# A change to a kernel

A Trainium2 kernel in raw Bass. Each change is traced through the code before it is run; then its result is given, and at the end why.

## The inputs

The reference program's inputs, by name, type and shape:

~~~text
L0_attn_x: float32 [8, 512, 128]
L0_attn_Q_w: float32 [16, 128, 64]
L0_attn_Q_b: float32 [16, 64]
L0_attn_K_w: float32 [16, 128, 64]
L0_attn_K_b: float32 [16, 64]
L0_attn_V_w: float32 [16, 128, 64]
L0_attn_V_b: float32 [16, 64]
L0_attn_O_w: float32 [16, 64, 128]
L0_attn_O_b: float32 [128]
L0_ffn_Wg: float32 [4, 128, 4]
L0_ffn_bg: float32 [4, 4]
L0_ffn_W1: float32 [4, 128, 512]
L0_ffn_b1: float32 [4, 512]
L0_ffn_W2: float32 [4, 512, 128]
L0_ffn_b2: float32 [4, 128]
L0_c: float32 [8, 128]
L0_wmod: float32 [128, 768]
~~~

## The kernel

This version passes the check below. Parts that the changes do not touch are left out, as marked.

~~~python
from contextlib import ExitStack
import concourse.bass as bass
from concourse import mybir
from concourse.alu_op_type import AluOpType as ALU
ACT = mybir.ActivationFunctionType
F32 = mybir.dt.float32
F32R = mybir.dt.float32r
AX_X = mybir.AxisListType.X
P = 128
EPS = 1e-5
NEG = -1.0e30
BIG = 3.0e38
def adaln_block(nc, ins, out):
    x_d, qw_d, qb_d, kw_d, kb_d, vw_d, vb_d, ow_d, ob_d, wg_d, bg_d, w1_d, b1_d, w2_d, b2_d, c_d, wmod_d = ins
    B, S, D = x_d.shape
    H, _, DH = qw_d.shape
    R, _, E = wg_d.shape
    F = w1_d.shape[2]
    TILES = S // P
    PAIRS = H // 2
    FC = F // P
    SCALE = float(DH) ** -0.5
    assert D == P and DH == 64 and S == 512 and TILES == 4 and H == 16 and E == 4
    P_OFF = [P * (i * (i + 1) // 2) for i in range(TILES + 1)]
    P_COLS = P_OFF[TILES]
# ... lines 26 to 29 left out
    BLOCKS = 2 * MOVED * P
# ... lines 31 to 33 left out
        [("q", 4, 0), ("k", 4, 0), ("v", 5, 0)],
        [("q", 5, 0), ("k", 5, 0), ("v", 6, 0)],
        [("q", 6, 0), ("k", 6, 0), ("v", 7, 0)],
        [("q", 7, 0), ("k", 7, 0)],
        [("q", 0, 1), ("k", 0, 1), ("v", 0, 1), ("v", 1, 1)],
        [("q", 1, 1), ("k", 1, 1), ("v", 2, 1)],
    ]
# ... lines 41 to 50 stand in the diff
    PLACE = {0: (0, 3 * P), 1: (5, 0), 2: (0, 0), 3: (2, 0)}
    def there(b):
        return not isinstance(b, int) or 0 <= b < B
    with ExitStack() as whole:
        def sb(ctx, name, shape, dt=F32):
            return ctx.enter_context(nc.sbuf_tensor(name, shape, dt))
        def sem(name):
            return whole.enter_context(nc.semaphore(name))
# ... lines 59 to 64 left out
        biasT = sb(whole, "biasT", [P, 48])
# ... lines 66 to 70 left out
        QB, KB, B1, B2, OB = 0, PAIRS, 2 * PAIRS, 2 * PAIRS + NB1, 2 * PAIRS + NB1 + E
        VB = OB + 1
        NROWS = VB + PAIRS
        earlier = sb(whole, "earlier", [P, E, E])
        ps = [whole.enter_context(nc.psum_tensor(f"bank{i}", [P, 512], F32)) for i in range(8)]
        dve_waited = sem("dve_waited")
# ... lines 77 to 85 left out
        w_hi = {"wo": sb(whole, "wo_hi", [P, H * DH], F32R)}
        w_lo = {"wo": sb(whole, "wo_lo", [P, H * DH], F32R)}
        norm2 = sb(whole, "norm2", [P, TILES * D])
        gated = sb(whole, "gated", [P, S])
        att = [sb(whole, f"att{i}", [P, S]) for i in range(2)]
# ... lines 91 to 97 left out
        with ExitStack() as ctx:
            for n in ("wq", "wk", "wv"):
                w_hi[n] = sb(ctx, n + "_hi", [P, H * DH], F32R)
                w_lo[n] = sb(ctx, n + "_lo", [P, H * DH], F32R)
            v_sb = [sb(ctx, f"v_sb{i}", [P, TILES, H // 2 * DH]) for i in range(2)]
            prob = sb(ctx, "prob", [P, 4, P_COLS])
# ... lines 104 to 106 left out
            blocks = sb(ctx, "blocks", [P, BLOCKS])
            q_sb = [sb(ctx, f"q_sb{i}", [P, S]) for i in range(2)]
            k_sb = [sb(ctx, f"k_sb{i}", [P, S]) for i in range(2)]
            h_f = gated
            h_hi = sb(ctx, "h_hi", [P, S], F32R)
            h_lo = sb(ctx, "h_lo", [P, S], F32R)
            norm1 = sb(ctx, "norm1", [P, TILES * D])
            mask = sb(ctx, "mask", [P, S])
# ... lines 115 to 120 stand in the diff
            rstd1 = sb(ctx, "rstd1", [P, TILES])
            raw = {n: prob[:, i, 0:H * DH] for i, n in enumerate(w_names)}
            wmod_raw = cur_all[:, 0:6 * D]
            c_sb = cur_all[0:B, 1024:1024 + D]
            c_act = cur_all[0:B, 1152:1152 + D]
            c_tanh = cur_all[0:B, 1280:1280 + D]
            siluT = cur_all[:, 1408:1408 + B]
            rows = cur_all[0:NROWS, 1536:1536 + P]
# ... lines 129 to 143 left out
        sp_waited = sem("sp_waited")
        blocks_in = sem("blocks_in")
        blocks_dram = nc.dram_tensor("prob_blocks", (2, P, BLOCKS), F32, kind="Internal").ap()
        pe_item = {n: sem("pe_" + n) for n in ("q", "k", "v", "h", "h2")}
        pe_s = sem("pe_s")
        pe_t = sem("pe_t")
        pe_pv = sem("pe_pv")
        pe_o = sem("pe_o")
        pe_yt = sem("pe_yt")
# ... lines 153 to 160 stand in the diff
        dve_y = sem("dve_y")
        dve_x1 = sem("dve_x1")
        dve_bn1 = sem("dve_bn1")
        dve_bn2 = sem("dve_bn2")
        dve_ve1 = sem("dve_ve1")
        dve_ve2 = sem("dve_ve2")
# ... lines 167 to 173 stand in the diff
        pool_rstd2 = sem("pool_rstd2")
        def after(eng, s, n):
            if not isinstance(n, int) or n > 0:
                eng.wait_ge(s, n)
        def nth(kind, index, b):
            per_row = {"q": PAIRS, "k": PAIRS, "v": 2 * TILES, "h": 1, "h2": 1}[kind]
            return b * per_row + index + 1
        def items(b, s, part):
            return [(kind, index, b + rel) for kind, index, rel in ITEMS[s] if there(b + rel) and (kind == "v") == (part == 1)]
        def bank_of(kind, index):
            return {"q": 0, "k": 1, "v": 3 if index == 1 else 2, "h": 3, "h2": 3}[kind]
        def scored(b, s):
            return (b, s + 1) if s + 1 < PAIRS else (b + 1, 0)
        def weighted(b, s):
            return (b, s - 1) if s else (b - 1, PAIRS - 1)
# ... lines 189 to 193 left out
        def tile_count(b, pair, i, h):
            return (b * PAIRS + pair) * 8 + TILE_ORDER.index(i) * 2 + h
# ... lines 196 to 237 left out
        act_cur = sem("act_cur")
# ... lines 239 to 251 left out
        cw_dram = nc.dram_tensor("expert_weights", (ROWS, E, S), F32, kind="Internal").ap()
# ... lines 253 to 270 left out
        def _(sp):
            sp.dma_start(c_sb, c_d).then_inc(ld_c, 16)
            xv = x_d.rearrange("b (t p) d -> p (b t) d", p=P)
            xs = x_sb[:, :].rearrange("p (n d) -> p n d", d=D)
            sp.dma_start(xs[:, 0:TILES, :], xv[:, 0:TILES, :]).then_inc(ld_x[0], 16)
            def load_weights(n, d):
                sp.dma_start(raw[n].rearrange("p (h d) -> p h d", d=DH), d.rearrange("h m d -> m h d")).then_inc(ld_w[n], 16)
            load_weights("wq", qw_d)
            load_weights("wk", kw_d)
            sp.dma_start(rows[QB:QB + PAIRS, :], qb_d.rearrange("(n two) d -> n (two d)", two=2)).then_inc(ld_bias, 16)
            sp.dma_start(rows[KB:KB + PAIRS, :], kb_d.rearrange("(n two) d -> n (two d)", two=2)).then_inc(ld_bias, 16)
            sp.dma_start(rows[B1:B1 + NB1, :], b1_d.rearrange("e (c f) -> (e c) f", f=P)).then_inc(ld_bias, 16)
            sp.dma_start(rows[B2:B2 + E, :], b2_d).then_inc(ld_bias, 16)
            sp.dma_start(rows[OB:OB + 1, :], ob_d.rearrange("(a m) -> a m", a=1)).then_inc(ld_bias, 16)
            sp.dma_start(rows[VB:VB + PAIRS, :], vb_d.rearrange("(n two) d -> n (two d)", two=2)).then_inc(ld_bias, 16)
            load_weights("wv", vw_d)
            sp.dma_start(raw["wo"].rearrange("p (n m) -> p n m", m=D),
                         ow_d.rearrange("(n two) d m -> (two d) n m", two=2)).then_inc(ld_w["wo"], 16)
            sp.dma_start(xs[:, TILES:, :], xv[:, TILES:, :]).then_inc(ld_x[1], 16)
            def load_experts(s):
                if s == 0:
                    sp.dma_start(w1_raw[:, :].rearrange("p (e f) -> p e f", e=E), w1_d.rearrange("e h f -> h e f")).then_inc(ld_ffn, 16)
                if s == 1:
                    sp.dma_start(w2_raw[:, :].rearrange("p (e c h) -> p e c h", e=E, c=FC),
                                 w2_d.rearrange("e (c p) h -> p e c h", p=P)).then_inc(ld_ffn, 16)
                if s == 2:
                    sp.dma_start(wg_sb[:, :].rearrange("p (r e) -> p r e", r=R), wg_d.rearrange("r h e -> h r e")).then_inc(ld_ffn, 16)
                if s == 3:
                    for t in range(TILES):
                        sp.dma_start(bg_sb[:, :, t, :], bg_d.partition_broadcast(P)).then_inc(ld_ffn, 16)
            def blocks_step(b, s):
                sp.wait_ge(dve_blocks, (b * PAIRS + s) * 2 + 2)
# ... lines 303 to 314 stand in the diff
            with sp.Fori(1, B) as b:
                for s in range(PAIRS):
                    blocks_step(b, s)
            out_v = out.rearrange("b (t p) d -> b p t d", p=P)
            def spread(k, q):
                sp.wait_ge(dve_gate, (q * ROWS + k) * GATE + GATE)
                for g in range(TILES):
                    sp.dma_start(cw_dram[k].rearrange("e (g t x) -> g t e x", g=TILES, x=32)[g],
                                 cwT[k][32 * g:32 * g + TILES * E, :]).then_inc(cw_out, 16)
                sp.wait_ge(cw_out, (q * ROWS + k) * (16 * TILES) + 16 * TILES)
                for e in range(E):
                    sp.dma_start(cwb[k][:, e, :], cw_dram[k, e].partition_broadcast(P)).then_inc(cw_in[k][e], 16)
            def store(k, pb):
                row = pb * ROWS + k
                sp.wait_ge(dve_res, row + 1)
                sp.dma_start(out_v[bass.ds(row, 1)].rearrange("b p t d -> p (b t) d"),
# ... lines 331 to 338 left out
            loops(sp, body)
            for half in range(2):
                sp.wait_ge(dve_res, B + half)
                sp.dma_start(out_v[B - 1, :, 2 * half:2 * half + 2, :],
                             x_sb[:, (B - 1) * S + half * HALF:(B - 1) * S + (half + 1) * HALF].rearrange("p (t d) -> p t d", d=D)
                             ).then_inc(stored, 16)
            sp.wait_ge(stored, 16 * (B + 1))
        @block.tensor
        def _(pe):
# ... lines 348 to 359 left out
            def bank_read(bank, b, s):
                row, pair = scored(b, s)
                if there(row):
                    after(pe, dve_min, tile_count(row, pair, 0 if bank < 2 else 3, bank % 2) + 1)
            def item(b, s, kind, index, row):
                bank_read(bank_of(kind, index), b, s)
                bank = ps[bank_of(kind, index)]
                if kind in ("q", "k", "v") and index == 0 and isinstance(row, int) and row == 0:
                    pe.wait_ge(pool_wlo if kind == "v" else dve_wlo, 2 if kind == "k" else 1)
                if kind in ("q", "k"):
                    if kind == "q" and index == 0:
                        pe.wait_ge(pool_hlo, row + 1)
                    w = slice(index * P, (index + 1) * P)
                    name = "w" + kind
                    three(bank[:, :], w_hi[name][:, w], w_lo[name][:, w], h_hi[:, :], h_lo[:, :]).then_inc(pe_item[kind], 1)
                if kind == "v":
                    half, t = divmod(index, TILES)
                    tok, cols = slice(t * P, (t + 1) * P), slice(half * 512, (half + 1) * 512)
                    three(bank[:, :], h_hi[:, tok], h_lo[:, tok], w_hi["wv"][:, cols], w_lo["wv"][:, cols]).then_inc(pe_item[kind], 1)
            def scores(b, s, i):
# ... lines 380 to 386 stand in the diff
                    late = [index + rel * 2 * TILES for kind, index, rel in ITEMS[s - 1] if kind == "v"]
                    if late:
                        after(pe, act_item["v"], nth("v", late[-1], b - 1 if s == 0 else b))
                    if s == 5:
                        after(pe, dve_item["h2"], b)
                    if s == 6 and there(b + 1):
                        after(pe, dve_item["h"], b + 2)
                tok, keys = slice(i * P, (i + 1) * P), slice(0, (i + 1) * P)
                bank, col = PLACE[i]
                for h in range(2):
                    half = slice(DH * h, DH * (h + 1))
                    nc.tensor.matmul(ps[bank + h][:, col:col + (i + 1) * P], q_sb[pair % 2][half, tok], k_sb[pair % 2][half, keys],
# ... lines 399 to 403 left out
                start = (2 * pair + h) % 4 * PT_COLS + PT_OFF[j] - PT_OFF[2]
                return pt[:, start:start + S - j * P]
            def values(b, s):
                row, pair = weighted(b, s)
                if pair % (PAIRS // 2) == 0:
                    after(pe, act_item["v"], nth("v", TILES * (pair * 2 // PAIRS) + TILES - 1, row))
# ... lines 410 to 416 stand in the diff
                for j in range(TILES):
                    for h in range(2):
                        head = pair * 2 + h
                        v = slice(head % (H // 2) * DH, (head % (H // 2) + 1) * DH)
                        last = nc.tensor.matmul(ps[4][h * DH:(h + 1) * DH, j * P:S], v_sb[head * 2 // H][:, j, v],
                                                weights_of(pair, h, j),
                                                start=(j == 0), stop=(j == TILES - 1))
# ... lines 424 to 431 stand in the diff
                    after(pe, dve_pt, b * PAIRS + s)
                for z, (h, i, j) in enumerate(TURNED[4 * g:4 * g + 4]):
                    col = P_OFF[i] + j * P
                    last = nc.tensor.transpose(ps[4 + g][:, z * P:(z + 1) * P], prob[:, (2 * s + h) % 4, col:col + P], ident[:, :])
                last.then_inc(pe_t, 1)
            def project(b, pair):
                after(pe, pool_alo, b * PAIRS + pair + 1)
# ... lines 439 to 442 left out
                w = slice(pair * D, (pair + 1) * D)
                three(ps[7][:, :], w_hi["wo"][:, w], w_lo["wo"][:, w], att_hi[pair % 2][:, :], att_lo[pair % 2][:, :],
                      start=(pair == 0), stop=(pair == PAIRS - 1)).then_inc(pe_o, 1)
            def turn_gated(row):
                after(pe, dve_y, row + 1)
                for t in range(TILES):
                    tok = slice(t * P, (t + 1) * P)
                    last = nc.tensor.transpose(ps[7][:, tok], gated[:, tok], ident[:, :])
                last.then_inc(pe_yt, 1)
            def turn_normal(kind, row, bank):
                after(pe, dve_norm1 if kind == "h" else dve_norm2, row + 1)
                src = norm1 if kind == "h" else norm2
                for t in range(TILES):
                    tok = slice(t * P, (t + 1) * P)
                    last = nc.tensor.transpose(bank[:, tok], src[:, tok], ident[:, :])
                last.then_inc(pe_item[kind], 1)
            def step(b, s):
                for part, i in ORDER["pe"]:
                    if part == "scores" and there(scored(b, s)[0]):
                        scores(b, s, i)
                    if part == "turn" and there(b):
                        if s == 2 and i == 0 and there(b - 1):
                            turn_gated(b - 1)
                        turn(b, s, i)
                    if part == "values" and there(weighted(b, s)[0]):
                        values(b, s)
                    if part == "items":
                        for what in items(b, s, i):
                            item(b, s, *what)
                    if part == "project" and there(projected(b, s)[0]):
                        project(*projected(b, s))
                    if (part, i, s) == ("rows", 0, 4) and there(b - 1):
                        bank_read(3, b, s)
                        turn_normal("h2", b - 1, ps[3])
                    if (part, i, s) == ("rows", 1, 5) and there(b + 1):
# ... lines 478 to 481 left out
            nc.tensor.transpose(ps[4][:, 0:NROWS], rows, ident[0:NROWS, 0:NROWS]).then_inc(su_pe, 1)
# ... lines 483 to 501 left out
            def hidden(n, q):
                k, e = divmod(n, E)
                if isinstance(q, int) and q == 0 and k == 0:
                    pe.wait_ge(dve_clo, 1)
                    if e in ACT_SPLITS:
                        pe.wait_ge(ffn_dve_wlo, ACT_SPLITS.index(e) + 1)
                    else:
                        pe.wait_ge(ffn_pool_wlo, 2 * POOL_SPLITS.index(e) + 1)
                for c in range(FC):
                    after(pe, dve_lo, q * (UNITS * FC) + (n - 1) * FC + c + 1)
                    w = slice(c * P, (c + 1) * P)
# ... lines 513 to 515 left out
            def expert(n, q):
                e = n % E
                after(pe, dve_share, q * UNITS + n - 1)
                if isinstance(q, int) and q == 0 and n < E:
                    if e in ACT_SPLITS:
                        pe.wait_ge(ffn_dve_wlo, len(ACT_SPLITS) + ACT_SPLITS.index(e) + 1)
                    else:
                        pe.wait_ge(ffn_pool_wlo, 2 * POOL_SPLITS.index(e) + 2)
# ... lines 524 to 530 left out
            def finish(k, pb):
                pe.wait_ge(dve_fin, pb * ROWS + k + 1)
                after(pe, dve_res, pb * ROWS + k)
                for t in range(TILES):
                    tok = slice(t * P, (t + 1) * P)
                    last = nc.tensor.transpose(ps[7][:, tok], fin[k][:, tok], ident[:, :])
                last.then_inc(pe_fin, 1)
            def body(pb, r, q, first, last):
                opening = first and not there(pb - 1)
# ... lines 540 to 546 stand in the diff
                    if last and n == LAST:
                        finish(0, pb)
                    if n == E - 1:
                        gate(1, r, q)
                    if n == LAST and not final:
                        gate(0, 0 if last else r + 1, q + 1)
                    hidden(n, q)
# ... lines 554 to 561 left out
                    if opening and n == 4:
                        turn_normal("h2", B - 1, ps[7])
# ... lines 564 to 568 left out
            for half in range(2):
                y, cols = ps[5 + half][:, 0:HALF], slice(half * HALF, (half + 1) * HALF)
# ... lines 571 to 576 left out
            for half in range(2):
                pe.wait_ge(dve_fin, B + half)
                for t in range(2):
                    tok = slice((2 * half + t) * P, (2 * half + t + 1) * P)
# ... lines 581 to 583 left out
        def _(act):
# ... lines 585 to 587 left out
            def split(name):
                act.wait_ge(ld_w[name], 16)
                nc.scalar.copy(w_hi[name][:, :], raw[name]).then_inc(su_whi, 1)
            split("wq")
            split("wk")
            def item(kind, index, row):
                bank = ps[bank_of(kind, index)]
                if kind == "q":
# ... lines 596 to 601 stand in the diff
                    nc.scalar.copy(v_sb[half][:, t, :], bank[:, :]).then_inc(act_item["v"], 1)
            def normed(row):
                act.wait_ge(dve_item["h"], row + 1)
                nc.scalar.copy(h_hi[:, :], h_f[:, :]).then_inc(act_item["h"], 1)
            def exps(b, pair, i):
                w = slice(P_OFF[i], P_OFF[i + 1])
                for h in range(2):
                    head = 2 * pair + h
                    after(act, dve_min, tile_count(b, pair, i, h) + 1)
                    if isinstance(b, int) and b == 0 and pair < 2 and i == TILE_ORDER[0]:
# ... lines 612 to 622 stand in the diff
            def step(b, s):
                for part, i in ORDER["act"]:
                    if part == "scores" and there(scored(b, s)[0]):
                        exps(*scored(b, s), i)
                    if part == "rows" and s == H_SLOT and there(b + 1):
# ... lines 628 to 635 stand in the diff
            normed(0)
            split("wv")
            split("wo")
            act.wait_ge(su_dve, 7)
            for s in (6, 7):
                step(-1, s)
            for s in range(PAIRS):
# ... lines 643 to 656 left out
            def gelu(n, q, c):
                act.wait_ge(pe_hid, q * (UNITS * FC) + n * FC + c + 1)
                b1 = B1 + (n % E) * FC + c
                nc.scalar.activation(ps[c][:, :], ps[c][:, :], ACT.Gelu_apprx_tanh,
                                     bias=biasT[:, b1:b1 + 1]).then_inc(act_hid, 1)
# ... lines 662 to 667 left out
            def load(k, pb):
                if there(pb - 1):
                    act.wait_ge(dve_fin, (pb - 1) * ROWS + k + 1)
                else:
                    act.wait_ge(dve_item["h2"], k + 1)
                act.sem_inc(act_waited, 1)
                nc.scalar.copy(cur[k][:, :], cur_all[:, bass.ds((pb * ROWS + k) * S, S)]).then_inc(act_cur, 1)
            def bring(k, pb):
                act.wait_ge(pool_clo, pb * (R * ROWS) if k else (pb - 1) * (R * ROWS) + 1)
                act.sem_inc(act_waited, 1)
                nc.scalar.copy(upcoming[:, :], cur_all[:, bass.ds((pb * ROWS + k) * S, S)]).then_inc(act_next, 1)
            def body(pb, r, q, first, last):
                for n in range(UNITS):
# ... lines 681 to 689 left out
                    high(n, q, 3)
                    if first and n == 0 and there(pb - 1):
                        bring(1, pb)
                    if last and n == 4 and not isinstance(pb, int):
                        bring(0, pb + 1)
                    if first and n == 2 and there(pb - 1):
                        load(1, pb)
                    if last and n == 6 and not isinstance(pb, int):
                        load(0, pb + 1)
            load(0, 0)
            nc.scalar.copy(cur_hi[0][:, :], cur_all[:, 0:S]).then_inc(act_chi, 1)
            act.wait_ge(ld_ffn, 16 * (3 + TILES))
            for e in ACT_SPLITS:
                nc.scalar.copy(w1_hi[:, e, :], w1_raw[:, e * F:(e + 1) * F]).then_inc(ffn_act_whi, 1)
            for e in ACT_SPLITS:
                w = slice(e * FC * D, (e + 1) * FC * D)
                nc.scalar.copy(w2_hi[:, e, :, :], w2_raw[:, w].rearrange("p (c d) -> p c d", d=D)).then_inc(ffn_act_whi, 1)
            load(1, 0)
            loops(act, body)
        @block.vector
# ... lines 710 to 719 stand in the diff
                nc.vector.tensor_scalar(h_f[:, :], ps[bank_of("h", 0)][:, :], modT[:, 1, bass.ds(row, 1)], modT[:, 0, bass.ds(row, 1)],
                                        ALU.mult, ALU.add).then_inc(dve_item["h"], 1)
            def minima(b, pair, i):
                w = (i + 1) * P
                bank, col = PLACE[i]
                for h in range(2):
                    after(dve, pe_s, tile_count(b, pair, 0 if i == 2 else i, h) + 1)
                    dve.sem_inc(dve_waited, 1)
                    nc.vector.tensor_tensor_reduce(neg_s[i][:, h, :], ps[bank + h][:, col:col + w], mask[:, S - w:S],
                                                   -SCALE, BIG, ALU.add, ALU.min, negmax[:, h, i:i + 1]).then_inc(dve_min, 1)
            def turned(b, s, g):
                after(dve, pe_t, (b * PAIRS + s) * 2 + g + 1)
                dve.sem_inc(dve_waited, 1)
# ... lines 733 to 739 stand in the diff
                turned_to = blocks[:, :].rearrange("p (j h t x) -> p h t j x", j=4, h=2, t=MOVED)
                for i in TILE_ORDER[2 * n:2 * n + 2]:
                    keys = min(2, i + 1)
                    last = nc.vector.transpose(turned_to[:, :, i:i + 3 * keys - 2:3, :, :],
                                               prob[:, 2 * s % 4:2 * s % 4 + 2, P_OFF[i]:P_OFF[i] + keys * P]
                                               .rearrange("p h (t j x) -> p h t j x", t=keys, j=4))
                last.then_inc(dve_blocks, 1)
            def inverse(b, pair, n):
# ... lines 748 to 753 stand in the diff
                for t in range(TILES):
                    last = nc.vector.bn_stats(stats[:, t, :], x_sb[:, bass.ds(row * S + t * D, D)])
                last.then_inc(s_bn, 1)
                after(dve, s_bn, row * 2 + 1)
                dve.sem_inc(dve_waited, 1)
                for t in range(TILES):
# ... lines 760 to 762 left out
                nc.vector.tensor_scalar(ve[:, :], mv[:, :, 1], EPS, None, ALU.add).then_inc(s_ve, 1)
            def normalise(row, norm, mv, rstd, s_rstd, s_norm):
                after(dve, s_rstd, row + 1)
                for t in range(TILES):
                    last = nc.vector.tensor_scalar(norm[:, t * D:(t + 1) * D], x_sb[:, bass.ds(row * S + t * D, D)],
                                                   mv[:, t, 0:1], rstd[:, t:t + 1], ALU.subtract, ALU.mult)
                last.then_inc(s_norm, 1)
            def gate_attention(row):
                after(dve, pe_o, (row + 1) * PAIRS)
                nc.vector.tensor_scalar(gated[:, :], ps[7][:, :], biasT[:, OB:OB + 1], modT[:, 2, bass.ds(row, 1)],
                                        ALU.add, ALU.mult).then_inc(dve_y, 1)
            def add_attention(row):
                after(dve, pe_yt, row + 1)
                xr = x_sb[:, bass.ds(row * S, S)]
                nc.vector.tensor_tensor(xr, ps[7][:, :], xr, ALU.add).then_inc(dve_x1, 1)
            def modulate2(row, bank):
                after(dve, pe_item["h2"], row + 1)
                nc.vector.tensor_scalar(cur_all[:, bass.ds(row * S, S)], bank[:, :], modT[:, 4, bass.ds(row, 1)],
                                        modT[:, 3, bass.ds(row, 1)], ALU.mult, ALU.add).then_inc(dve_item["h2"], 1)
            def rows_(b, s, i):
# ... lines 783 to 791 left out
                if (s, i) == (4, 1) and there(b - 1):
                    normalise(b - 1, norm2, mv2, rstd2, pool_rstd2, dve_norm2)
                if (s, i) == (4, 1) and there(b + 1):
                    normalise(b + 1, norm1, mv1, rstd1, pool_rstd1, dve_norm1)
# ... lines 796 to 799 left out
            def step(b, s):
                for part, i in ORDER["dve"]:
                    if part == "scores" and there(scored(b, s)[0]):
                        minima(*scored(b, s), i)
                    if part == "turn" and there(b):
                        turned(b, s, i)
                    if part == "blocks" and there(b):
# ... lines 807 to 816 stand in the diff
            nc.vector.tensor_scalar(siluT, ps[2][:, 128:128 + B], 0.5, None, ALU.mult).then_inc(su_dve, 1)
            dve.wait_ge(ld_x[0], 16)
            rows_(-1, 3, 0)
            rows_(-1, 4, 1)
            dve.wait_ge(su_pe, 2)
            nc.vector.tensor_copy(modT[:, :, :], ps[5][:, 0:6 * B].rearrange("p (j b) -> p j b", b=B)).then_inc(su_dve, 1)
# ... lines 823 to 826 left out
            nc.vector.tensor_scalar(ga_pos_v, g, 0.0, 2.0, ALU.is_ge, ALU.mult)
            nc.vector.tensor_scalar(ga_neg_v, g, -1.0, None, ALU.mult)
            nc.vector.tensor_scalar(modT[:, 1:5:3, :], modT[:, 1:5:3, :], 1.0, None, ALU.add).then_inc(su_dve, 1)
# ... lines 830 to 833 left out
            nc.vector.scalar_tensor_tensor(out=g, in0=ga_neg_v, scalar=0.25, in1=ga_pos_v, op0=ALU.max, op1=ALU.mult).then_inc(su_dve, 1)
# ... lines 835 to 840 left out
            nc.vector.tensor_copy(biasT[:, 0:NROWS], ps[4][:, 0:NROWS]).then_inc(su_dve, 1)
# ... lines 842 to 860 left out
            def gates(k, r, q, part):
# ... lines 862 to 864 left out
                if part == 0:
                    dve.wait_ge(pe_gate, q * ROWS + k + 1)
                    for g in range(TILES):
                        rows = slice(32 * g, 32 * g + 32)
                        last = nc.vector.transpose(turned_logit[rows, :, :].rearrange("p t x -> p (t x)"), ps[6][rows, P * g:P * g + P])
                    last.then_inc(dve_gate, 1)
                if part == 1:
                    dve.wait_ge(dve_gate, base + 1)
                    nc.vector.tensor_tensor(logit[:, :, :], turned_logit[:, :, 0:E], turned_logit[:, :, E:2 * E], ALU.add).then_inc(dve_gate, 1)
                if part == 2:
                    dve.wait_ge(dve_gate, base + 2)
                    nc.vector.tensor_tensor(logit[:, :, :], logit[:, :, :],
                                            bg_sb[:, bass.ds(r, 1), :, :].rearrange("p r t e -> p (r t) e"), ALU.add).then_inc(dve_gate, 1)
# ... lines 878 to 880 left out
                if part == 3:
                    dve.wait_ge(dve_gate, base + 5)
                    nc.vector.tensor_tensor(eq[:, :, :, :], eq[:, :, :, :],
                                            earlier[:, :, :].unsqueeze(1).to_broadcast([P, TILES, E, E]), ALU.mult).then_inc(dve_gate, 1)
                    dve.wait_ge(dve_gate, base + 6)
                    nc.vector.tensor_tensor(gt[:, :, :, :], gt[:, :, :, :], eq[:, :, :, :], ALU.add).then_inc(dve_gate, 1)
                if part == 4:
                    dve.wait_ge(dve_gate, base + 7)
                    nc.vector.tensor_reduce(rank[:, :, :], gt[:, :, :, :], AX_X, ALU.add).then_inc(dve_gate, 1)
                    dve.wait_ge(dve_gate, base + 8)
                    nc.vector.tensor_scalar(chosen[:, :, :], rank[:, :, :], 2.0, 0.5, ALU.is_lt, ALU.mult).then_inc(dve_gate, 1)
                if part == 5:
                    dve.wait_ge(dve_gate, base + 9)
                    nc.vector.tensor_tensor(picked[:, :, :], logit[:, :, :], chosen[:, :, :], ALU.mult).then_inc(dve_gate, 1)
                    dve.wait_ge(dve_gate, base + 10)
                    nc.vector.tensor_reduce(pair_sum[:, :], picked[:, :, :], AX_X, ALU.add).then_inc(dve_gate, 1)
                    dve.wait_ge(dve_gate, base + 11)
                    nc.vector.scalar_tensor_tensor(out=gap[:, :, :], in0=pair_sum[:, :].unsqueeze(2).to_broadcast([P, TILES, E]),
                                                   scalar=-1.0, in1=logit[:, :, :], op0=ALU.mult, op1=ALU.add).then_inc(dve_gate, 1)
            def weights(n, q):
                dve.wait_ge(act_tanh, q * ROWS + n // E + 1)
                done = q * ROWS + n // E
                nc.vector.scalar_tensor_tensor(out=cw2[:, 0:TILES * E].rearrange("p (t e) -> p t e", e=E), in0=th[:, :, :],
                                               scalar=1.0, in1=chosen[:, :, :], op0=ALU.add, op1=ALU.mult).then_inc(dve_gate, 1)
# ... lines 905 to 911 left out
            def shares(n, q):
# ... lines 913 to 916 left out
                nc.vector.scalar_tensor_tensor(out=share[n % 2][:, :], in0=ps[4 + n % 2][:, :], scalar=biasT[:, B2 + e:B2 + e + 1],
                                               in1=cwb[n // E][:, e, :], op0=ALU.add, op1=ALU.mult).then_inc(dve_share, 1)
            def finish(k, pb):
                dve.wait_ge(pool_cur, (pb * R + R - 1) * UNITS + (k + 1) * E)
                nc.vector.tensor_scalar(fin[k][:, :], cur[k][:, :], modT[:, 5, bass.ds(pb * ROWS + k, 1)], None,
                                        ALU.mult).then_inc(dve_fin, 1)
            def result(k, pb):
                dve.wait_ge(pe_fin, pb * ROWS + k + 1)
                xr = x_sb[:, bass.ds((pb * ROWS + k) * S, S)]
                nc.vector.tensor_tensor(xr, ps[7][:, :], xr, ALU.add).then_inc(dve_res, 1)
# ... lines 927 to 939 left out
            def body(pb, r, q, first, last):
                opening = first and not there(pb - 1)
                final = last and isinstance(pb, int)
                for n in range(UNITS):
# ... lines 944 to 985 left out
                    if opening and n == 3:
                        normalise(B - 1, norm2, mv2, rstd2, pool_rstd2, dve_norm2)
                    if opening and n == 5:
                        modulate2(B - 1, ps[7])
            dve.wait_ge(pe_pv, B * PAIRS)
# ... lines 991 to 996 left out
            def split_second_weights():
                for i, e in enumerate(ACT_SPLITS):
                    dve.wait_ge(ffn_act_whi, len(ACT_SPLITS) + i + 1)
                    w = slice(e * FC * D, (e + 1) * FC * D)
# ... lines 1001 to 1004 left out
            nc.vector.memset(cw2[:, :], 0.0).then_inc(dve_waited, 1)
# ... lines 1006 to 1011 left out
            nc.vector.tensor_scalar(fin[1][:, :], cur[1][:, :], scale, None, ALU.mult).then_inc(dve_last, 1)
            for half in range(2):
                cols = slice(half * HALF, (half + 1) * HALF)
                dve.wait_ge(pe_y, added + 1 + half)
                nc.vector.scalar_tensor_tensor(out=share[1][:, cols], in0=ps[5 + half][:, 0:HALF], scalar=biasT[:, B2 + E - 1:B2 + E],
                                               in1=cwb[1][:, E - 1, cols], op0=ALU.add, op1=ALU.mult).then_inc(dve_share, 1)
                dve.wait_ge(dve_last, 1)
                dve.wait_ge(dve_share, added + 1 + half)
                nc.vector.scalar_tensor_tensor(out=fin[1][:, cols], in0=share[1][:, cols], scalar=scale, in1=fin[1][:, cols],
                                               op0=ALU.mult, op1=ALU.add).then_inc(dve_fin, 1)
            for half in range(2):
                dve.wait_ge(pe_fin, B + half)
                xr = x_sb[:, (B - 1) * S + half * HALF:(B - 1) * S + (half + 1) * HALF]
                nc.vector.tensor_tensor(xr, ps[7 if half == 0 else 4][:, 0:HALF], xr, ALU.add).then_inc(dve_res, 1)
        @block.gpsimd
        def _(pool):
# ... lines 1028 to 1034 left out
            nc.gpsimd.affine_select(out=tri, in_=tri, compare_op=ALU.is_ge, fill=NEG, base=0,
                                    pattern=[[-1, P]], channel_multiplier=1).then_inc(su_const, 1)
            nc.gpsimd.memset(wg_all[:, :, :].bitcast(F32), 0.0).then_inc(pool_wg, 1)
            nc.gpsimd.memset(earlier[:, :, :], 1.0).then_inc(f_const, 1)
            pool.wait_ge(f_const, 1)
            nc.gpsimd.affine_select(out=earlier[:, :, :], in_=earlier[:, :, :], compare_op=ALU.is_gt, fill=0.0, base=0,
                                    pattern=[[1, E], [-1, E]], channel_multiplier=0).then_inc(f_const, 1)
# ... lines 1042 to 1059 stand in the diff
                nc.gpsimd.tensor_tensor(att_lo[pair % 2][:, :], att[pair % 2][:, :], att_hi[pair % 2][:, :].bitcast(F32),
                                        ALU.subtract).then_inc(pool_alo, 1)
            def root1(row):
                after(pool, dve_ve1, row + 1)
                nc.gpsimd.tensor_tensor(rstd1[:, :], ve1[:, :], minus_half[:, :], ALU.pow).then_inc(pool_rstd1, 1)
            def low(row):
                pool.wait_ge(act_item["h"], row + 1)
                nc.gpsimd.tensor_tensor(h_lo[:, :], h_f[:, :], h_hi[:, :].bitcast(F32), ALU.subtract).then_inc(pool_hlo, 1)
            def step(b, s):
                for part, i in ORDER["pool"]:
                    if part == "split":
# ... lines 1071 to 1078 stand in the diff
                        root1(b + 1)
                    if (part, i, s) == ("rows", 1, H_SLOT) and there(b + 1):
                        low(b + 1)
            root1(0)
            low(0)
            for n, name in enumerate(("wv", "wo")):
                pool.wait_ge(su_whi, n + 3)
# ... lines 1086 to 1096 left out
            def split_cur(k, q, src):
                pool.sem_inc(pool_waited, 1)
                nc.gpsimd.tensor_scalar(cur_hi[k][:, :], src, 1.0, 1.0, ALU.mult, ALU.mult).then_inc(pool_chi, 1)
                pool.wait_ge(pool_chi, q * ROWS + k)
                nc.gpsimd.tensor_tensor(cur_lo[k][:, :], src, cur_hi[k][:, :].bitcast(F32), ALU.subtract).then_inc(pool_clo, 1)
            def add(n, q):
# ... lines 1103 to 1105 left out
                nc.gpsimd.tensor_tensor(cur[k][:, :], cur[k][:, :], share[n % 2][:, :], ALU.add).then_inc(pool_cur, 1)
# ... lines 1107 to 1113 left out
            def body(pb, r, q, first, last):
                for n in range(UNITS):
                    if n >= 2:
                        if first and n % E == 2:
                            pool.wait_ge(act_cur, pb * ROWS + n // E + 1)
                        add(n - 2, q)
                    elif not (first and not there(pb - 1)):
                        add(n + UNITS - 2, q - 1)
# ... lines 1122 to 1125 left out
                    if n == 5 and not (last and isinstance(pb, int)):
                        pool.wait_ge(pe_gate, q * ROWS + 2)
                        pool.sem_inc(pool_waited, 1)
# ... lines 1129 to 1135 left out
            def split_weights(raw, hi, lo, count):
                nc.gpsimd.tensor_scalar(hi, raw, 1.0, 1.0, ALU.mult, ALU.mult).then_inc(ffn_pool_whi, 1)
# ... lines 1138 to 1143 left out
            pool.wait_ge(dve_item["h2"], 2)
            split_cur(1, 0, cur_all[:, S:2 * S])
            pool.wait_ge(ld_ffn, 16 * (3 + TILES))
            for i, e in enumerate(POOL_SPLITS):
                w = slice(e * F, (e + 1) * F)
# ... lines 1149 to 1152 left out
            add(UNITS - 2, PAIRED * R - 1)
_INS = ["L0_attn_x", "L0_attn_Q_w", "L0_attn_Q_b", "L0_attn_K_w", "L0_attn_K_b", "L0_attn_V_w", "L0_attn_V_b", "L0_attn_O_w",
        "L0_attn_O_b", "L0_ffn_Wg", "L0_ffn_bg", "L0_ffn_W1", "L0_ffn_b1", "L0_ffn_W2", "L0_ffn_b2", "L0_c", "L0_wmod"]
def kernel(**inputs):
# ... lines 1157 to 1161 left out
    for name in _INS:
        a = np.ascontiguousarray(inputs[name])
        arrays["in_" + name] = a
        args.append(nc.dram_tensor("in_" + name, a.shape, mybir.dt.from_np(a.dtype), kind="ExternalInput").ap())
    out = nc.dram_tensor("out_x", inputs["L0_attn_x"].shape, F32, kind="ExternalOutput").ap()
# ... lines 1167 to 1169 left out
~~~

## The check

Each version is built for the chip and then run in the instruction-level simulator with its race detector on. The run must end, and the outputs must be finite and agree with the reference within bounds. A version can fail by a data race, a semaphore race, a deadlock, NaN or inf, wrong values, a read of memory that it has not written, or a refusal by the build. The simulator fills memory that was never written with NaN and refuses most reads of bytes that still belong to an earlier tile.

## Change 1, to the kernel above

~~~diff
--- before.py
+++ after.py
@@ -41,10 +41,10 @@
     ORDER = {
         "pe": [("scores", 1), ("scores", 2), ("scores", 0), ("scores", 3), ("turn", 0), ("turn", 1),
                ("items", 0), ("project", 0), ("rows", 1), ("items", 1), ("values", 0), ("rows", 0)],
-        "act": [("scores", 1), ("scores", 2), ("scores", 0), ("turn", 0), ("items", 0), ("scores", 3), ("items", 1), ("values", 0), ("rows", 0)],
-        "dve": [("rows", 0), ("scores", 1), ("scores", 2), ("scores", 0), ("blocks", 0), ("scores", 3), ("rows", 4), ("blocks", 1), ("rows", 1),
-                ("inverse", 0), ("items", 0), ("turn", 1), ("inverse", 1), ("rows", 2), ("rows", 3)],
-        "pool": [("rows", 0), ("split", 0), ("inverse", 0), ("inverse", 1), ("rows", 1)],
+        "act": [("scores", 1), ("scores", 2), ("scores", 0), ("turn", 0), ("items", 0), ("scores", 3), ("items", 1), ("rows", 0)],
+        "dve": [("blocks", 0), ("blocks", 1), ("rows", 0), ("scores", 1), ("scores", 2), ("scores", 0), ("scores", 3), ("rows", 4), ("rows", 1),
+                ("inverse", 0), ("turn", 1), ("values", 0), ("inverse", 1), ("rows", 2), ("rows", 3)],
+        "pool": [("rows", 0), ("split", 0), ("rows", 1)],
     }
     TILE_ORDER = (1, 2, 0, 3)
     H_SLOT = 5
@@ -115,6 +115,7 @@
             negmax = sb(ctx, "negmax", [P, 2, TILES])
             sums = sb(ctx, "sums", [P, 4, TILES])
             rinv = sb(ctx, "rinv", [P, 4, TILES])
+            rinvb = sb(ctx, "rinvb", [P, 2, S])
             bn1 = sb(ctx, "bn1", [P, TILES, 6])
             mv1 = sb(ctx, "mv1", [P, TILES, 2])
             ve1 = sb(ctx, "ve1", [P, TILES])
@@ -153,8 +154,7 @@
         act_item = {n: sem("act_" + n) for n in ("q", "k", "v", "h")}
         act_exp = sem("act_exp")
         act_pt = sem("act_pt")
-        act_att = sem("act_att")
-        dve_item = {n: sem("dve_" + n) for n in ("q", "k", "v", "h", "h2")}
+        dve_item = {n: sem("dve_" + n) for n in ("h", "h2")}
         dve_min = sem("dve_min")
         dve_pt = sem("dve_pt")
         dve_rinv = sem("dve_rinv")
@@ -167,7 +167,11 @@
         dve_norm1 = sem("dve_norm1")
         dve_norm2 = sem("dve_norm2")
         pool_hlo = sem("pool_hlo")
-        pool_prob = sem("pool_prob")
+        dve_att = sem("dve_att")
+        rinv_out = sem("rinv_out")
+        rinv_in = sem("rinv_in")
+        rinv_dram = nc.dram_tensor("inverse_sums", (2, 2, TILES, P), F32, kind="Internal").ap()
+        pool_att = sem("pool_att")
         pool_ahi = sem("pool_ahi")
         pool_alo = sem("pool_alo")
         pool_rstd1 = sem("pool_rstd1")
@@ -303,12 +307,24 @@
                 sp.sem_inc(sp_waited, 1)
                 after(sp, blocks_in, (b * PAIRS + s - 1) * 64)
                 sp.dma_start(blocks_dram[s % 2], blocks[:, :]).then_inc(blocks_out, 16)
+                sp.wait_ge(dve_rinv, (b * PAIRS + s) * 2 + 2)
+                sp.sem_inc(sp_waited, 1)
+                after(sp, rinv_in, (b * PAIRS + s - 1) * 32)
+                heads = slice(2 * s % 4, 2 * s % 4 + 2)
+                sp.dma_start(rinv_dram[s % 2].rearrange("h t p -> p (h t)"),
+                             rinv[:, heads, :].rearrange("p h t -> p (h t)"), allow_slow_non_contiguous=True).then_inc(rinv_out, 16)
                 sp.wait_ge(blocks_out, (b * PAIRS + s) * 16 + 16)
                 sp.sem_inc(sp_waited, 1)
                 after(sp, pe_pv, b * PAIRS + s - 1)
                 for j in range(4):
                     sp.dma_start(pt0[32 * j:32 * j + 32, s % 2, :, :],
                                  blocks_dram[s % 2].rearrange("(i a) (j x) -> j a i x", i=4, j=4)[j]).then_inc(blocks_in, 16)
+                sp.wait_ge(rinv_out, (b * PAIRS + s) * 16 + 16)
+                sp.sem_inc(sp_waited, 1)
+                after(sp, dve_att, b * PAIRS + s - 1)
+                for h in range(2):
+                    sp.dma_start(rinvb[DH * h:DH * (h + 1), s % 2, :],
+                                 rinv_dram[s % 2, h].rearrange("t p -> (t p)").partition_broadcast(DH)).then_inc(rinv_in, 16)
             for s in range(PAIRS):
                 blocks_step(0, s)
                 load_experts(s)
@@ -380,7 +396,7 @@
                 row, pair = scored(b, s)
                 if i == 1:
                     after(pe, act_item["q"], nth("q", pair, row))
-                    after(pe, dve_item["k"], nth("k", pair, row))
+                    after(pe, act_item["k"], nth("k", pair, row))
                     if there(b):
                         after(pe, dve_pt, b * PAIRS + s)
                 if i == 3:
@@ -410,7 +426,7 @@
                 if there(b):
                     after(pe, act_pt, b * PAIRS + s + 1)
                 else:
-                    after(pe, act_att, row * PAIRS + pair)
+                    after(pe, dve_att, row * PAIRS + pair)
                     after(pe, act_pt, row * PAIRS + pair + 1)
                 after(pe, dve_pt, row * PAIRS + pair + 1)
                 after(pe, blocks_in, (row * PAIRS + pair) * 64 + 64)
@@ -424,8 +440,8 @@
                 last.then_inc(pe_pv, 1)
             def turn(b, s, g):
                 if g == 0:
-                    after(pe, pool_prob, (b * PAIRS + s) * 2 + 2)
-                    after(pe, act_att, b * PAIRS + s - 1)
+                    after(pe, act_exp, (b * PAIRS + s) * 8 + 8)
+                    after(pe, dve_att, b * PAIRS + s - 1)
                 elif there(scored(b, s)[0]):
                     after(pe, dve_min, tile_count(*scored(b, s), 1, g - 1) + 1)
                 else:
@@ -540,7 +556,7 @@
                 final = last and isinstance(pb, int)
                 for n in range(UNITS):
                     if opening and n == 0:
-                        pe.wait_ge(act_att, B * PAIRS)
+                        pe.wait_ge(dve_att, B * PAIRS)
                         gate(0, r, q)
                     if first and n == 3 and there(pb - 1):
                         finish(1, pb - 1)
@@ -596,6 +612,10 @@
                     act.wait_ge(pe_item["q"], nth("q", index, row))
                     nc.scalar.activation(q_sb[index % 2][:, :], bank[:, :], ACT.Identity,
                                          bias=biasT[:, QB + index:QB + index + 1]).then_inc(act_item["q"], 1)
+                if kind == "k":
+                    act.wait_ge(pe_item["k"], nth("k", index, row))
+                    nc.scalar.activation(k_sb[index % 2][:, :], bank[:, :], ACT.Identity,
+                                         bias=biasT[:, KB + index:KB + index + 1]).then_inc(act_item["k"], 1)
                 if kind == "v":
                     half, t = divmod(index, TILES)
                     act.wait_ge(pe_item["v"], nth("v", index, row))
@@ -612,11 +632,6 @@
                         act.wait_ge(dve_wlo if pair == 0 else pool_wlo, h + 1)
                     nc.scalar.activation(prob[:, head % 4, w], neg_s[i][:, h, :], ACT.Exp, scale=-1.0,
                                          bias=negmax[:, h, i:i + 1], accum_out=sums[:, head % 4, i:i + 1]).then_inc(act_exp, 1)
-            def attended(b, pair):
-                after(act, pe_pv, b * PAIRS + pair + 1)
-                after(act, pool_alo, b * PAIRS + pair - 1)
-                nc.scalar.activation(att[pair % 2][:, :], ps[4][:, :], ACT.Identity,
-                                     bias=biasT[:, VB + pair:VB + pair + 1]).then_inc(act_att, 1)
             def turned(b, s):
                 after(act, pe_t, (b * PAIRS + s) * 2 + 1)
                 nc.scalar.copy(pt_place(s, 0), ps[4][:, :]).then_inc(act_pt, 1)
@@ -628,8 +643,6 @@
                         normed(b + 1)
                     if part == "turn" and there(b):
                         turned(b, s)
-                    if part == "values" and there(weighted(b, s)[0]):
-                        attended(*weighted(b, s))
                     if part == "items":
                         for what in items(b, s, i):
                             item(*what)
@@ -710,10 +723,14 @@
         def _(dve):
             dve.wait_ge(su_tanh, 1)
             nc.vector.scalar_tensor_tensor(out=c_act, in0=c_tanh, scalar=1.0, in1=c_sb, op0=ALU.add, op1=ALU.mult).then_inc(su_dve, 1)
-            def key(index, row):
-                dve.wait_ge(pe_item["k"], nth("k", index, row))
-                nc.vector.tensor_scalar(k_sb[index % 2][:, :], ps[bank_of("k", index)][:, :], biasT[:, KB + index:KB + index + 1], None,
-                                        ALU.add).then_inc(dve_item["k"], 1)
+            def attended(b, pair):
+                after(dve, pe_pv, b * PAIRS + pair + 1)
+                dve.sem_inc(dve_waited, 1)
+                after(dve, rinv_in, (b * PAIRS + pair) * 32 + 32)
+                dve.sem_inc(dve_waited, 1)
+                after(dve, pool_alo, b * PAIRS + pair - 1)
+                dve.sem_inc(dve_waited, 1)
+                nc.vector.tensor_tensor(att[pair % 2][:, :], ps[4][:, :], rinvb[:, pair % 2, :], ALU.mult).then_inc(dve_att, 1)
             def modulate1(row):
                 dve.wait_ge(pe_item["h"], row + 1)
                 after(dve, pool_hlo, row)
@@ -733,7 +750,7 @@
                 bank = ps[4 + g][:, 0:256]
                 nc.vector.tensor_copy(pt_place(s, g), bank).then_inc(dve_pt, 1)
             def turn_blocks(b, s, n):
-                after(dve, pool_prob, (b * PAIRS + s) * 2 + n + 1)
+                after(dve, act_exp, (b * PAIRS + s) * 8 + n * 4 + 4)
                 if n == 0:
                     after(dve, blocks_out, (b * PAIRS + s) * 16)
                 dve.sem_inc(dve_waited, 1)
@@ -748,6 +765,7 @@
                 heads = slice(2 * pair % 4, 2 * pair % 4 + 2)
                 tiles = slice(0, 4, 3) if n else slice(1, 3)
                 after(dve, act_exp, (b * PAIRS + pair) * 8 + n * 4 + 4)
+                after(dve, rinv_out, (b * PAIRS + pair - 1) * 16)
                 nc.vector.reciprocal(rinv[:, heads, tiles], sums[:, heads, tiles]).then_inc(dve_rinv, 1)
             def moments(row, stats, mv, ve, s_bn, s_ve):
                 dve.sem_inc(dve_waited, 1)
@@ -807,10 +825,8 @@
                         turn_blocks(b, s, i)
                     if part == "inverse" and there(scored(b, s)[0]):
                         inverse(*scored(b, s), i)
-                    if part == "items":
-                        for kind, index, row in items(b, s, 0):
-                            if kind == "k":
-                                key(index, row)
+                    if part == "values" and there(weighted(b, s)[0]):
+                        attended(*weighted(b, s))
                     if part == "rows":
                         rows_(b, s, i)
             dve.wait_ge(su_pe, 1)
@@ -1042,18 +1058,12 @@
             def root2(row):
                 after(pool, dve_ve2, row + 1)
                 nc.gpsimd.tensor_tensor(rstd2[:, :], ve2[:, :], minus_half[:, :], ALU.pow).then_inc(pool_rstd2, 1)
-            def normalise(b, pair, n):
-                after(pool, dve_rinv, (b * PAIRS + pair) * 2 + n + 1)
+            def split(b, pair):
+                after(pool, dve_att, b * PAIRS + pair + 1)
                 pool.sem_inc(pool_waited, 1)
-                for h in range(2):
-                    head = (2 * pair + h) % 4
-                    for i in TILE_ORDER[2 * n:2 * n + 2]:
-                        w = slice(P_OFF[i], P_OFF[i + 1])
-                        last = nc.gpsimd.tensor_scalar(prob[:, head, w], prob[:, head, w], rinv[:, head, i:i + 1], 1.0,
-                                                       ALU.mult, ALU.mult)
-                last.then_inc(pool_prob, 1)
-            def split(b, pair):
-                after(pool, act_att, b * PAIRS + pair + 1)
+                nc.gpsimd.tensor_scalar(att[pair % 2][:, :], att[pair % 2][:, :], biasT[:, VB + pair:VB + pair + 1], 1.0,
+                                        ALU.add, ALU.mult).then_inc(pool_att, 1)
+                pool.wait_ge(pool_att, b * PAIRS + pair + 1)
                 pool.sem_inc(pool_waited, 1)
                 nc.gpsimd.tensor_scalar(att_hi[pair % 2][:, :], att[pair % 2][:, :], 1.0, 1.0, ALU.mult, ALU.mult).then_inc(pool_ahi, 1)
                 after(pool, pool_ahi, b * PAIRS + pair + 1)
@@ -1071,8 +1081,6 @@
                         row, pair = projected(b, s)
                         if there(row):
                             split(row, pair)
-                    if part == "inverse" and there(scored(b, s)[0]):
-                        normalise(*scored(b, s), i)
                     if (part, i, s) == ("rows", 0, 3) and there(b - 1):
                         root2(b - 1)
                     if (part, i, s) == ("rows", 0, 3) and there(b + 1):
~~~

### Trace

1. Hunks in order.
 - ORDER: act loses ("values",0); dve puts both "blocks" first, drops "items", gains ("values",0) between ("turn",1) and ("inverse",1); pool loses "inverse".
 - New `rinvb` [P,2,512] F32, 4096 bytes per partition.
 - Semaphores: `act_att`, `dve_item` q/k/v and `pool_prob` go; `dve_att`, `rinv_out`, `rinv_in`, `pool_att` and DRAM `rinv_dram` (2,2,4,128) come.
 - sp: stores rinv and reloads it broadcast into `rinvb`.
 - pe: k wait moves to `act_item["k"]`; `act_att` waits become `dve_att`; `turn` waits `act_exp`.
 - act: gains the k evacuation, loses `attended`. dve: loses `key`, gains `attended` (ps[4] times rinvb); `turn_blocks` waits `act_exp`; `inverse` also waits `rinv_out`.
 - pool: loses `normalise`; `split` adds the V bias in place.

2. Algebra. Before, prob was scaled by 1/sum, then the V bias was added to the product. Now ps[4] = sum(exp*v), att = ps[4]*rinv[query], then + bias. These agree. Is the layout right? `values` writes ps[4] partitions 64h..64h+63, columns as queries. `rinvb[DH*h:DH*(h+1), s%2, :]` receives `rinv_dram[s%2,h]` flattened (t p), i.e. query t*128+p. The store gives dram[h,t,p] from rinv[p, head, t]; h stride 512 and t stride 128 merge, 8 elements per partition on both sides. Heads slice 2s%4..+2 matches `inverse`. The values land correctly.

3. rinv store. sp waits `dve_rinv >= (8b+s)*2+2`: both `inverse` halves of pair s, done in dve step s-1. Store s=0 waits for 2, made in step(-1,7). WAR: `inverse` of pair p waits `rinv_out >= (p-1)*16`, so stores 0..p-2 are complete, and pair p-2 is the one using the same heads. p=1: 0, skipped; p=2: 16, store 0; p=8 (row 1, pair 0): 8+0-1=7, stores 0..6. Each store is waited by sp before the next, so the counts do not mix.

4. rinv_dram slot reuse. The store of pair s waits `rinv_in >= (s-1)*32`, so loads 0..s-2 are done, the last of them being the slot's reader. The load waits `rinv_out` full, as the Trainium skill's DMA page demands for a DMA that reads another's output.

5. rinvb reuse. The load of pair s waits `dve_att >= s-1`, so pairs 0..s-2 are attended. RAW: `attended(p)` waits `rinv_in >= (p+1)*32`. Question: can load p+1's increments help meet that? Of the waits before load p+1, `dve_att >= p`, which is attended(p-1), and `rinv_in >= p*32` do not say that load p is complete; sp also waits for `blocks_out` and `rinv_out` there. The DMA page warns that two DMAs in flight on one semaphore may fill each other's count. The `blocks_in` waits have the same shape (64 per pair, gated by `pe_pv >= s-1`) and are accepted by the check in the passing version. This is the same queue and issue order, so the check's rule for that form is evidence but not proof. It stays open as a modest risk.

6. Cycles. dve step s: turn_blocks(s) needs exps(s) from act step s-1 and `blocks_out >= s*16`, issued in sp step s-1 before any rinv wait. minima(s+1) needs pe scores. inverse(s+1,0) needs store s-1. attended(s-1) needs pe values(s-1) in pe step s and load s-1. sp step s-1 needs dve_blocks(s-1), dve_rinv(s-1), `dve_att >= s-2`, all from dve steps up to s-1, and `pe_pv >= s-2` from pe. pe before values(s-1) needs minima(s+1), act_pt(s), act v evacuations and project. turn(s,0) needs `dve_att >= s-1`, attended(s-2), made in dve step s-1. No loop among printed lines. Middle trip s=4: attended(3) waits rinv_in 128, whose load waits dve_att 2, made in dve step 2.

7. ps[4]. turn(s,0) overwrites only after attended(s-2). values(s-1) waits `act_pt >= s+1`, after act copied the transposes out. The next turn(s+1,0) waits `dve_att >= s`, attended(s-1). For the last row, `values` waits dve_att row*8+7, and phase two's gate waits `dve_att >= 8B`. No two engines share the bank at once.

8. k move. Act writes k_sb after `pe_item["k"]`; the scores that read k_sb two pairs back precede that matmul on PE, whose matmuls complete in program order. Bank 1 is rewritten by scores tile 2 only after tile 1's wait `act_item["k"]`. biasT for KB: act waits `su_dve >= 7` before step(-1,6), as for q. All k entries lie in part 0. Operands are legal: PSUM in, SBUF F32 out.

9. prob without pool. turn waits `act_exp >= (8b+s)*8+8`, all eight. turn_blocks n=0 waits +4 (tiles 1,2), n=1 waits +8; this matches exps order 1,2,0,3. WAR: exps(p) waits dve_min(p); minima(p) in dve step p-1 follows turn_blocks(p-2), and scores(p) waits `dve_pt >= p-1`, which follows turn(p-2). neg_s and negmax: minima(p) follows inverse(p-1,0/1), which waited for all exps of p-1. The blocks-first order does not loosen that.

10. att. attended(p) waits `pool_alo >= p-1`, so splits 0..p-2 are done. Pool adds in place after `dve_att >= p+1`, then waits `pool_att` before att_hi. att_hi WAR with project(p-2): PE ran it before values(p), which attended(p) follows. GpSimd sees SBUF only; ps[4] is read by Vector with a single PSUM input.

11. Tail. attended(B-1,7) needs dve step(B,0), since weighted(B,0)=(B-1,7). The dve lines that call the steps (842 to 860) are left out and unchanged. Without the call, pe would stop at `dve_att >= 8B`. This cannot be settled from the printed lines. The row work for b-1 is also dispatched by such steps, so a call is plausible.

12. Space and aliasing. rinvb adds 4 KiB to phase one; the total cannot be formed because the allocations stand partly in left-out lines. Phase-two buffers reuse that memory; `gate` waits for attended's end, while other phase-two writers stand partly in left-out lines.

13. Weighing. The printed protocol closes in counts, layout and order. Remaining risks are the shared `rinv_in` count, the unseen step(B,0) call on dve, and phase-two reuse. The riskiest new access is attended's read of rinvb, closed by `after(dve, rinv_in, (b * PAIRS + pair) * 32 + 32)` if same-queue DMA counts are accepted as for blocks_in. The forecast is a pass.

Verdict before the run: it passes the check (chance of passing: 68 in 100).

### Result

The version failed with a data race.

~~~text
RaceCondition: Single-core race (core 0)
READ(v_sb1) without proper synchronization with prior op WRITE(cur0) which is Activation instruction #787, but this READ is only synchronized with Activation instructions through #786.
Prior Instruction I-5170 : ACT TensorCopy out=[dt.float32@cur0_set:[[512, 128], [1, 512]]] in=[dt.float32@cur_all_set:[[4096, 128], [1, 512]]]  update:S[act_cur]++1
Current Instruction I-2137 :  PE Matmult wait:S[blocks_in]>=4032 out=[dt.float32@bank4_set:[[512, 64], [1, 512]]] in=[dt.float32@pt0_set:[[3584, 128], [32, 4], [448, 4], [1, 32]], dt.float32@v_sb1_set+256:[[2048, 128], [1, 64]]] start_tensor_calc=True stop_tensor_calc=False tile_size=(128, 64) tile_position=(0, 0) 
~~~

## Trying a fix

The message has PE read `v_sb1` in `values`, synchronized with Activation only through #786, while Activation #787 writes `cur0`: the copy of `load(0, 0)`. With `blocks_in` at 4032 = 63 * 64, the read belongs to pair 62 counted from 0. The two tensors evidently share bytes. `load(0, 0)` waits only `dve_item["h2"] >= 1`, row 0's item. Before the change, `attended` on Activation waited `pe_pv` for every pair, which kept Activation behind the last product. Moving `attended` to Vector removed that, so Activation can enter phase two early. A repair has to order Activation after the last `values` and the last `attended`, which also reads phase-one `rinvb`. One wait for `dve_att >= B * PAIRS` before `load(0, 0)` does both. Pool's `split` and PE's `gate` already wait on `dve_att`; Vector waits `pe_pv`.

~~~diff
--- before.py
+++ after.py
@@ -710,4 +710,5 @@
                     if last and n == 6 and not isinstance(pb, int):
                         load(0, pb + 1)
+            act.wait_ge(dve_att, B * PAIRS)
             load(0, 0)
             nc.scalar.copy(cur_hi[0][:, :], cur_all[:, 0:S]).then_inc(act_chi, 1)
~~~

The last `attended` follows the last `pe_pv`, so the new wait puts every read of `v_sb1` before the write of `cur0`. Its count is the final one of `dve_att`, so no later increment races it. Activation has issued its phase-one work by then, so no cycle appears. No space is added. Remaining risks are a phase-two writer or an Activation write in left-out lines, and a second fault hidden behind this one. A pass is expected. Chance of passing: 82 in 100.

The patched version passed the check.

The run confirms that ordering `load(0, 0)` behind the final `dve_att` clears the race; the patched version was not run on a chip. The patch cures the fault but adds more order than the message asks: a wait for `pe_pv` at `B * PAIRS` covers its read. "A repair has to order" Activation after "the last `attended`" too is unproven, since no placement of `rinvb` is printed.

## Why change 1 failed

The deciding rule is that engines run in parallel and are ordered only by semaphores (Trainium skill, architecture page). Before the change, `attended` sat in Activation's own in-order queue, so its wait on `pe_pv` protected everything issued later there, `load(0, 0)` included. That the call for the last pair came before `load(0, 0)` is inferred: it stands in left-out lines. A chip could overwrite V before or while PE reads it and give wrong sums; this was not run.

The trace in hindsight. Step 12 went wrong. It said "Phase-two buffers reuse that memory; `gate` waits for attended's end" and passed over the other writers as partly left out. `gate` is a PE action and does not hold back `load(0, 0)` on Activation, which is printed. Step 1 recorded that act loses `attended`, but no step listed its `pe_pv` wait and asked which later Activation instruction had relied on it. The placement of `cur` is not printed, yet the step already took the reuse as given. Step 13 then went wrong in saying that the printed protocol closes in order: the wait of `load(0, 0)` is printed, and it does not cover the last `values`.

The shared `rinv_in` count of step 5 remains in the patched version. The increments of load p+1 are not ordered after the wait of `attended(p)`, but sp issues load p+1 only after the full `blocks_out` count of the 128-partition store that it issued behind load p on the same queue, and so after all the increments of load p.

To carry over. When a block with a wait moves from one engine to another, list the waits the old queue loses and find the later instructions on it that relied on them, such as writes to memory reused from an earlier phase, since an in-order queue may have carried that ordering unseen.
